# A change to a kernel

A Trainium2 kernel in raw Bass. Each change is traced through the code before it is run; then its result is given, and at the end why.

## The inputs

From the reference program:

~~~python
kernel_name = 'mk_hybrid_d2_jaxref_r8_256fc8'
~~~

The reference program's inputs, by name, type and shape:

~~~text
L0_attn_a_x: float32 [2, 1024, 128]
L0_attn_a_w_in: float32 [384, 128]
L0_attn_a_w_out: float32 [128, 128]
L0_attn_b_norm1_w: float32 [128]
L0_attn_b_norm2_w: float32 [128]
L0_attn_b_g_wq: float32 [128, 128]
L0_attn_b_g_kv_down: float32 [128, 32]
L0_attn_b_g_k_up: float32 [32, 32]
L0_attn_b_g_v_up: float32 [32, 32]
L0_attn_b_g_wo: float32 [128, 128]
L0_attn_b_l_wq: float32 [128, 128]
L0_attn_b_l_wk: float32 [128, 32]
L0_attn_b_l_wv: float32 [128, 32]
L0_attn_b_l_wo: float32 [128, 128]
L0_ffn_w_freq_real: float32 [128, 128]
L0_ffn_w_freq_imag: float32 [128, 128]
L0_ffn_bias: float32 [128]
L1_attn_a_W: float32 [128, 128]
L1_attn_a_b: float32 [128]
L1_attn_b_sf_w: float32 [128, 128]
L1_attn_b_sf_b: float32 [128]
L1_attn_b_mask: float32 [128, 128]
L1_attn_b_wq: float32 [128, 128]
L1_attn_b_bq: float32 [128]
L1_attn_b_wk: float32 [128, 128]
L1_attn_b_bk: float32 [128]
L1_attn_b_wv: float32 [128, 128]
L1_attn_b_bv: float32 [128]
L1_attn_b_wo: float32 [128, 128]
L1_attn_b_bo: float32 [128]
L1_attn_b_ff1_w: float32 [512, 128]
L1_attn_b_ff1_b: float32 [512]
L1_attn_b_ff2_w: float32 [128, 512]
L1_attn_b_ff2_b: float32 [128]
L1_attn_b_g1: float32 [128]
L1_attn_b_b1: float32 [128]
L1_attn_b_g2: float32 [128]
L1_attn_b_b2: float32 [128]
L1_attn_b_g3: float32 [128]
L1_attn_b_b3: float32 [128]
L1_ffn_input_ids: int32 [2, 64]
L1_ffn_gate_w: float32 [16, 128]
L1_ffn_gate_b: float32 [16]
L1_ffn_w13: float32 [16, 128, 128]
L1_ffn_w2: float32 [16, 128, 64]
L1_ffn_w13_s: float32 [128, 128]
L1_ffn_w2_s: float32 [128, 64]
~~~

## The kernel

This version passes the check below. Parts that the changes do not touch are left out, as marked.

~~~python
from contextlib import ExitStack
import numpy as np
import concourse.bass as bass
from concourse import mybir
F32 = mybir.dt.float32
BF16 = mybir.dt.bfloat16
BF16_NP = mybir.dt.np(BF16)
ALU = mybir.AluOpType
ACT = mybir.ActivationFunctionType
AX = mybir.AxisListType
B, S, E = 2, 1024, 128
T = B * S
CH = 512
NC = T // CH
CB = S // CH
P = 128
H, D = 16, E // 16
KVH = 4
G = 4
NG = H // G
KT = S // P
VW = 2 * D
ROWS = 9 * D
PAD = 64
SL = S + PAD
XROWS = 16
WIN_A, WIN_L = 64, 32
HB = P // 2
W_A, W_L = P + WIN_A, HB + WIN_L
NEG = -1e30
SCALE = float(1.0 / np.sqrt(np.float32(D)))
NE, INTER, TOPK = 16, 64, 4
# ... lines 33 to 37 left out
AW, AG, AL, AR = 0, 1, 2, 3
# ... lines 39 to 46 left out
    ("l_wq", 128), ("l_wqr", 128), ("l_wk", 32), ("l_wkr", 32), ("l_wv", 32), ("l_wo", 128),
    ("f_re", 128), ("f_im", 128), ("loc_w", 128),
    ("sf_w", 128), ("sf_m", 128), ("r_wq", 128), ("r_wk", 128), ("r_wv", 128), ("r_wo", 128), ("r_bv", 128),
    ("ff1", FF), ("ff2", FF), ("gate_w", NE), ("gate_b", NE),
    ("w_gate", NPAIR * 128 + INTER), ("w_up", NPAIR * 128 + INTER), ("w_down", NPAIR * 128 + 128),
]
VCOLS = ["n1", "n2", "f_b", "loc_b", "sf_b", "r_bq", "r_bk", "r_bo", "ff1_b0", "ff1_b1", "ff1_b2", "ff1_b3",
# ... lines 54 to 62 stand in the diff
    for name, n in spec:
        out[name] = (at, at + n)
        at += n
    return out, at
WAT, WN = columns(WCOLS)
CAT, CN = columns(CCOLS)
BAT, BN = columns(BCOLS)
VAT = {name: i for i, name in enumerate(VCOLS)}
def build(nc, xt, wp, vp, cp, bp, rope_q, rope_k, bias_q, bias_k, out):
    ctx = ExitStack()
    with ctx:
        def sb(name, shape, dt):
            return ctx.enter_context(nc.sbuf_tensor(name, shape, dt))
        def sem(name):
            return ctx.enter_context(nc.semaphore(name))
        x = sb("x", [P, T], F32)
        hz = sb("hz", [P, G * (S + SL) // 2], F32)
        h, z = hz[:, 0:T], hz[:, T:2 * T]
        wsb = sb("wsb", [P, WN], F32)
        vsb = sb("vsb", [P, len(VCOLS)], F32)
        csb = sb("csb", [P, CN], F32)
        bsb = sb("bsb", [P, BN], BF16)
        eps = sb("eps", [P, 6], F32)
        fm = sb("fm", [P, 128], F32)
        g_kv = sb("g_kv", [P, 2 * P + KVH * D], F32)
        rq = sb("rq", [P, G * (S + SL) // 2], F32)
        rope = rq[:, 0:2 * S].rearrange("p (k s) -> p k s", k=2)
        qd = rq[:, 2 * S:2 * S + T + WIN_L]
        nsq = sb("nsq", [P, NC, CH], F32)
        nrr = sb("nrr", [P, NC, CH], F32)
        vbuf = sb("vbuf", [P, B * KT * H * VW], F32)
        aux = sb("aux", [P, 6 * CH], F32)
        mxq = sb("mxq", [P, B, G * KT], F32)
        mxt = aux[0:G * KT, 0:4 * P].rearrange("p (k i s) -> p k i s", k=2, i=2)
        mxp = aux[0:G * KT, 4 * P:7 * P].bitcast(BF16).rearrange("p (k i s) -> p k i s", k=2, i=3)
        stf = sb("stf", [P, B * G * (S + SL) // 2], F32)
        work = sb("work", [P, 16 * CH], F32)
        stacks = []
        for room in (stf[:, 0:G * (S + SL) // 2], stf[:, G * (S + SL) // 2:], rq[:], hz[:]):
            half = room.bitcast(BF16)
# ... lines 103 to 111 stand in the diff
        kz = stf[:, 0:NG * T].rearrange("p (g t) -> p g t", g=NG)
        kn = z
        probs = work[:].rearrange("p (n h s) -> p n h s", n=4, h=G)
        half_out = [t[:].rearrange("p c s -> p (c s)") for t in (nsq, nrr)]
        guess, inverse = aux[:, 0:CH], aux[:, CH:2 * CH]
        nums = aux[:, 2 * CH:2 * CH + T]
        wbf = work[:, 0:12 * CH].bitcast(BF16).rearrange("p (t b i s) -> p t b i s", t=2, b=B, i=3)
        qf = work[:, 12 * CH:14 * CH].rearrange("p (m s) -> p m s", m=2)
        rem = work[:, 14 * CH:16 * CH].rearrange("p (m s) -> p m s", m=2)
        rope_t = work[:, 0:12 * CH].rearrange("p (m k s) -> p m k s", m=4, k=3)
# ... lines 122 to 125 left out
        moe = work[:, 0:12 * CH].rearrange("p (k m s) -> p k m s", k=6, m=2)
# ... lines 127 to 130 left out
        ffh = work[:, 0:8 * CH].rearrange("p (m k s) -> p m k s", m=2, k=4)
        ps = ctx.enter_context(nc.psum_tensor("ps", [P, 8, CH], F32))
        def bank(i):
            return ps[:, i, :]
        def two(i):
            return ps[:, i:i + 2, :].rearrange("p a s -> p (a s)")
        def w_(name, rows=P):
            a, b = WAT[name]
            return wsb[0:rows, a:b]
        def d_(name):
            return wd[:, DENSE.index(name), :]
        def by_head(cols):
# ... lines 143 to 145 left out
        def c_(name, rows=P):
            a, b = CAT[name]
            return csb[0:rows, a:b]
        def b_(name):
            a, b = BAT[name]
            return bsb[:, a:b]
        def v_(name, rows=P):
# ... lines 153 to 225 left out
        q = dict(
# ... lines 227 to 240 left out
            ex=sem("probs_by_scalar"),
# ... lines 242 to 245 left out
            oc=sem("out_copied"),
# ... lines 247 to 256 left out
        GLOBAL_COUNTS = dict(mm=8, t=8, rot=8, sq=8, var=8, ln=8, r=8, q=4, kn=4, kz=9, v=4, vf=4, sc=144, ex=144, mk=40,
                             pv=72, oc=8, sel=2, whole=3, den=2, ld=2, r0=2, u=2, rv=2, each=8, o=5)
        WINDOW_COUNTS = dict(vf=4, vg=8, sc=64, ex=64, pv=16, oc=8, sel=2, whole=3, den=2, ld=2, r0=2, u=2, rv=2,
                             each=8, o=5)
        LOCAL_COUNTS = dict(GLOBAL_COUNTS, sc=32, ex=32, mk=16, pv=16, oe=4, oc=4, o=6)
        WAS = {a: {k: sum(n.get(k, 0) for n in (WINDOW_COUNTS, GLOBAL_COUNTS, LOCAL_COUNTS)[0:a]) for k in q}
               for a in (AW, AG, AL, AR)}
        s_wd = sem("weights_by_head")
# ... lines 265 to 270 stand in the diff
        w_n = sem("max_step")
        w_l = [sem(f"max_rows_loaded{b}") for b in range(2)]
        block = ctx.enter_context(nc.Block())
        def nrm(n):
            return [
                (x, z, "ln", None, None, (s_x, None)),
# ... lines 277 to 289 left out
        N_OF = {AW: 0, AG: 3, AL: 4, AR: 10}
        TWINS = {2: (3, 1e-6, 3), 8: (9, 1e-5, 4)}
        def second(n, c):
            return 4 * n + 4 * (c // 2) + c % 2 + 1
        def first(n, c):
# ... lines 295 to 297 left out
        def first_factor(n, c):
            return 4 * n + NC + c + 1 if n == 2 else first(n, c)
# ... lines 300 to 305 left out
        EARLY = {AW: 3, AG: 3, AL: 2, AR: 3}
# ... lines 307 to 309 left out
        def part_of(a, late):
            lo, hi = (CH * EARLY[a], T) if late else (0, CH * EARLY[a])
            w = (hi - lo) // 4
            return lo, w, CH * EARLY[a] // 4 if late else 0
        def divided_up_to(a, c):
            lo, w, _ = part_of(a, 0)
# ... lines 316 to 346 left out
        PASSES = [(b, g) for b in range(B) for g in range(NG)]
        def columns_of(g, ones):
            lo = D * (g % 2) + 2 * D * (g // 2 if not ones else 1 - g // 2)
            return slice(lo, lo + D)
# ... lines 351 to 357 left out
            if len(d) == 1:
                return heads[:, :, 0:P].unsqueeze(2)
            return heads.rearrange("p h (k s) -> p h k s", s=P)[:, :, 0::d[1] // P, :]
        def slot(u):
            return 2 * ((u + 1) % 3)
        def probs_of(n):
# ... lines 364 to 375 stand in the diff
                qs, ks = stacks[k]
                sp.dma_start(qs[ROWS:ROWS + XROWS], bias_q[:, G * k:G * (k + 1), :]).then_inc(w_st[k], 16)
                sp.dma_start(ks[ROWS:ROWS + XROWS], bias_k[:, G * k:G * (k + 1), :]).then_inc(w_st[k], 16)
            def x_load(c):
                sp.dma_start(ch(x, c), xt[:, c * CH:(c + 1) * CH]).then_inc(s_x[c], 16)
            n_first = CAT["dft_c"][0]
# ... lines 382 to 389 left out
            zeros = aux[0:B * NG * 3 * D // 2, 0:G * PAD].bitcast(BF16)
            sp.dma_start(scr_k.rearrange("b g d i h s -> (b g d i h) s")[:, 0:PAD], zeros).then_inc(s_pad, 16)
# ... lines 392 to 399 left out
            def store_part(b, t, i):
                sp.wait_ge([p_1, p_2, p_3][i], 2 * (CB * b + CB - 1) + t + 1)
                if t:
                    to = scr_k[b, :, :, i].rearrange("g d h s -> (g d) h s")[:, :, PAD:SL]
# ... lines 404 to 480 left out
        def _(pool):
            def third_parts():
                for m in range(2 * NC):
                    c, t = m // 2, m % 2
                    pool.wait_ge(p_2, m + 1)
                    part = wbf[:, t, c // CB, :, (c % CB) * CH:(c % CB + 1) * CH]
                    nc.gpsimd.tensor_tensor(part[:, 2], rem[:, t], part[:, 1], ALU.subtract).then_inc(p_3, 1)
            def set_value_columns(a):
                heads_own = a in (AW, AR)
                nc.gpsimd.memset(vbuf[:, B * KT * P:], 0.0).then_inc(s_vz, 1)
                pool.wait_ge(s_vz, {AW: 1, AG: 4, AR: 7}[a])
# ... lines 492 to 517 left out
            def even_pair_numerators(a, b):
                was = WAS[a]
                pool.wait_ge(q["oc"], was["oc"] + COPIES[a] // 4 * (2 * b + 1))
                nc.gpsimd.tensor_scalar(nums[:, b * S:(b + 1) * S], half_out[0][:, b * S:(b + 1) * S],
                                        c_("part")[:, 0:1], None, ALU.mult).then_inc(q["sel"], 1)
            def relu_attention():
# ... lines 524 to 528 left out
                for n in range(NS * len(PASSES)):
# ... lines 530 to 534 left out
                    if i in MASKED:
                        pool.wait_ge(q["ex"], was["ex"] + n + 1)
                        cells = diagonal_of(probs_of(n)[:, 0:2], i)
                        nc.gpsimd.tensor_tensor(cells, cells, c_("keep").unsqueeze(1).unsqueeze(1)
                                                .broadcast_to(list(cells.shape)), ALU.mult).then_inc(q["mk"], 1)
# ... lines 540 to 548 left out
            nc.gpsimd.memset(aux[:, 0:G * PAD], 0.0).then_inc(s_zero, 1)
# ... lines 550 to 556 left out
            for name in DENSE:
                if name in ("l_wk", "l_wkr"):
                    src = shared_key(w_(name))
                else:
                    src = w_(name).rearrange("p (g d h) -> p h g d", g=NG, d=D)
                nc.gpsimd.tensor_copy(by_head(d_(name)), src).then_inc(s_wd, 1)
# ... lines 563 to 569 left out
            for c in range(NC):
                pool.wait_ge(n_r, first_factor(2, c))
                pool.wait_ge(n_z, first(2, c))
# ... lines 573 to 581 left out
            for v in range(B * KT):
# ... lines 583 to 585 left out
                nc.gpsimd.tensor_tensor(blk, blk, c_("offdiag"), ALU.mult).then_inc(l_p, 1)
# ... lines 587 to 590 left out
        def _(act):
            def hidden_factor(n, c):
                act.wait_ge(n_ln, first(n, c))
                nc.scalar.activation(nsq[:, c], nsq[:, c], ACT.Exp, scale=-0.5).then_inc(n_r, 1)
            def norm(n):
                src, _, kind, _, _, _ = nrm(n)
                for c in range(NC):
# ... lines 598 to 600 left out
                    else:
                        wait_source(act, n, c)
                        nc.scalar.activation(nsq[:, c], ch(src, c), ACT.Square).then_inc(n_sq, 1)
                if n in TWINS:
                    _, e2, at = TWINS[n]
                    for c0 in range(0, NC, 2):
                        for c in (c0, c0 + 1):
                            act.wait_ge(n_var, squared_up_to(n, c))
                            nc.scalar.activation(nrr[:, c], bank(4 + c), ACT.Ln, scale=1.0 + e2,
                                                 bias=eps[:, at:at + 1]).then_inc(n_ln, 1)
                            act.wait_ge(n_ln, second(n, c))
                            nc.scalar.activation(nrr[:, c], nrr[:, c], ACT.Exp, scale=-0.5).then_inc(n_r, 1)
# ... lines 613 to 619 left out
                for c in range(NC):
# ... lines 621 to 624 left out
                    nc.scalar.activation(nrr[:, c], nrr[:, c], ACT.Exp, scale=-0.5).then_inc(n_r, 1)
            def parts():
                def part(m, n):
                    c, t = m // 2, m % 2
                    return wbf[:, t, c // CB, n, (c % CB) * CH:(c % CB + 1) * CH]
                for m in range(2 * NC + 1):
                    if m < 2 * NC:
                        act.wait_ge(p_f, m + 1)
                        nc.scalar.activation(part(m, 0), qf[:, m % 2], ACT.Copy).then_inc(p_1, 1)
                    if m:
                        act.wait_ge(p_r1, m)
                        nc.scalar.activation(part(m - 1, 1), rem[:, (m - 1) % 2], ACT.Copy).then_inc(p_2, 1)
            def reciprocal_guess(a, late):
                was, (_, w, at) = WAS[a], part_of(a, late)
                act.wait_ge(q["den"], was["den"] + late + 1)
                bias = {"bias": eps[:, 2:3]} if a == AR else {}
                own = guess[:, at:at + w]
                nc.scalar.activation(own, bank(DEN_BANK[a][late])[:, 0:w], ACT.Ln, **bias).then_inc(q["ld"], 1)
                act.wait_ge(q["ld"], was["ld"] + late + 1)
                nc.scalar.activation(own, own, ACT.Exp, scale=-1.0).then_inc(q["r0"], 1)
            def window_soft():
                for i in range(3):
                    act.wait_ge(s_sq[i], 16)
                for b in range(B):
                    act.wait_ge(s_scr[b], 16 * (6 if b else 3))
                def copy_half(k, half):
# ... lines 651 to 670 stand in the diff
            def normed_heads(a):
                was = WAS[a]
                for m in range(2 * NC + 1):
                    if m < 2 * NC:
                        rt_ = rope_t[:, m % 4]
                        act.wait_ge(q["rot"], was["rot"] + m + 1)
                        nc.scalar.activation(rt_[:, 1], rt_[:, 0], ACT.Square).then_inc(q["sq"], 1)
                    if m:
# ... lines 679 to 686 left out
                        nc.scalar.activation(rt_[:, 2], rt_[:, 2], ACT.Exp, scale=-0.5).then_inc(q["r"], 1)
                    if m and m % 2 == 0:
# ... lines 689 to 691 left out
                        for g in range(NG):
                            ins = nc.scalar.activation(
                                vq[:, 4 * c:4 * c + 4, g // 2, g % 2, columns_of(g, False)],
                                bank(6 + c % 2)[:, 0:4 * KVH * D].rearrange("p (t g d) -> p t g d", t=4, g=NG)
                                [:, :, g], ACT.Copy)
# ... lines 697 to 708 left out
            def global_soft():
                was = WAS[AG]
                for n in range(NS * len(PASSES)):
                    rotated_consumed(AG, n)
                    for k in range(2):
# ... lines 714 to 716 left out
                        nc.scalar.activation(probs_of(n)[:, 2 * k:2 * k + 2].rearrange("p h s -> p (h s)"),
                                             two(slot(2 * n + k)), ACT.Exp, scale=SCALE).then_inc(q["ex"], 1)
# ... lines 719 to 721 left out
                nc.scalar.activation(half_out[g // 2][:, b * S + CH:(b + 1) * S], bank(7), ACT.Copy)\
                    .then_inc(q["oc"], 1)
                reciprocal_guess(AG, 1)
            def local_soft():
                was = WAS[AL]
                def copy_even(k):
# ... lines 728 to 732 left out
                    nc.scalar.activation(to[:, :, W_L:P], two(6).rearrange("p (t s) -> p t s", s=P)[:, :, W_L:P],
                                         ACT.Copy).then_inc(q["oe"], 1)
                for n in range(2 * len(PASSES)):
                    rotated_consumed(AL, n)
                    for k in range(2):
# ... lines 738 to 741 left out
                        nc.scalar.activation(probs_of(n)[:, 2 * k:2 * k + 2, 0:w],
                                             ps[:, 2 * k:2 * k + 2, 0:w], ACT.Exp, scale=SCALE).then_inc(q["ex"], 1)
# ... lines 744 to 757 left out
            def relu_soft():
                was = WAS[AR]
                def copy_half(k, half):
                    b, g = PASSES[k]
                    act.wait_ge(q["pv"], was["pv"] + NS * k + LAST[half] + 1)
                    nc.scalar.activation(half_out[g // 2][:, b * S + half * CH:b * S + (half + 1) * CH],
                                         bank(6 + half), ACT.Copy).then_inc(q["oc"], 1)
                for n in range(NS * len(PASSES)):
# ... lines 766 to 769 left out
                    nc.scalar.activation(probs_of(n)[:, 0:2].rearrange("p h s -> p (h s)"),
                                         two(slot(2 * n)), ACT.Relu, scale=SCALE).then_inc(q["ex"], 1)
# ... lines 772 to 778 left out
            def loc_end():
                def copy_numerators(c):
                    act.wait_ge(l_pv, B * KT)
                    nc.scalar.activation(ch(nums, c), bank(4 + c), ACT.Copy).then_inc(d_n, 1)
# ... lines 783 to 786 left out
                nc.scalar.activation(guess, guess, ACT.Exp, scale=-1.0).then_inc(d_0, 1)
                for c in range(1, NC):
                    copy_numerators(c)
            def moe_layer(i):
# ... lines 791 to 793 left out
                for a in range(AHEAD):
# ... lines 795 to 799 left out
                    nc.scalar.activation(moe[:, 4, a % 2], bank(2 + a % 2), ACT.Copy).then_inc(e_a, 1)
# ... lines 801 to 830 left out
            for v in range(B * KT):
# ... lines 832 to 838 left out
                nc.scalar.activation(work[:, (4 + v % 2) * S:(5 + v % 2) * S],
                                     work[:, (2 + v % 2) * S:(3 + v % 2) * S], ACT.Exp).then_inc(l_e, 1)
# ... lines 841 to 861 left out
        def _(dve):
# ... lines 863 to 868 left out
            nc.vector.memzero(ps[:, 6:8, :]).then_inc(s_set, 1)
            def norm(n):
                src, dst, kind, g, b, _ = nrm(n)
                if n in TWINS:
                    _, to, _, g, b, _ = nrm(TWINS[n][0])
                    for c0 in range(0, NC, 2):
# ... lines 875 to 883 left out
                        for c in (c0, c0 + 1):
                            if n == 2:
                                nc.vector.tensor_copy(ch(dst, c), bank(c)).then_inc(n_z, 1)
                                continue
                            dve.wait_ge(n_r, first_factor(n, c))
                            nc.vector.tensor_tensor(ch(dst, c), bank(c), nsq[:, c], ALU.mult).then_inc(n_z, 1)
                    return
                for c in range(NC):
# ... lines 892 to 896 left out
                    elif g is None:
                        nc.vector.tensor_tensor(ch(dst, c), bank(c), nrr[:, c], ALU.mult).then_inc(n_z, 1)
                    else:
# ... lines 900 to 902 left out
                        nc.vector.tensor_scalar(ch(dst, c), ch(dst, c), v_(b), None, ALU.add).then_inc(n_z, 1)
            def residual(u, dst, c, bias=None, src=None):
                dve.wait_ge(s_lin, outputs(u, c))
                if u == U_SF:
                    dve.wait_ge(n_z, first(8, c))
# ... lines 908 to 921 left out
                nc.vector.tensor_tensor(ch(x, c), ch(x, c), ch(h, c), ALU.add).then_inc(s_res, 1)
            def parts():
# ... lines 924 to 929 left out
                def rest(m):
# ... lines 931 to 936 left out
                    part = wbf[:, t, c // CB, 0, (c % CB) * CH:(c % CB + 1) * CH]
                    nc.vector.tensor_tensor(rem[:, t], qf[:, t], part, ALU.subtract).then_inc(p_r1, 1)
# ... lines 939 to 948 left out
            def window_maxima():
                def step(k):
# ... lines 951 to 955 left out
                    nc.vector.tensor_scalar(top, bank(4)[0:G * KT, 0:P], -1.0, None, ALU.mult).then_inc(w_n, 1)
                    dve.wait_ge(w_n, n + 1)
                    nc.vector.tensor_copy(mxp[:, k % 2, 0], top).then_inc(w_c, 1)
                    dve.wait_ge(w_c, k + 1)
                    nc.vector.tensor_tensor(mxt[:, k % 2, 1], top, mxp[:, k % 2, 0], ALU.subtract).then_inc(w_n, 1)
                    dve.wait_ge(w_n, n + 2)
                    nc.vector.tensor_copy(mxp[:, k % 2, 1], mxt[:, k % 2, 1]).then_inc(w_n, 1)
# ... lines 963 to 988 stand in the diff
                was = WAS[a]
                def first_group_keys(c):
                    dve.wait_ge(q["kn"], was["kn"] + c + 1)
                    nc.vector.tensor_scalar(kz[:, 0, c * CH:(c + 1) * CH], ch(kn, c), group_mask(0), None, ALU.mult)\
                        .then_inc(q["kz"], 1)
                dve.wait_ge(s_rope, 16 * a)
                for m in range(2 * NC):
                    if m < 2 * NC:
                        c, rt_ = m // 2, rope_t[:, m % 4]
                        cols = slice((c % CB) * CH, (c % CB + 1) * CH)
# ... lines 999 to 1002 left out
                        nc.vector.tensor_tensor(rt_[:, 0], bank(pair(a, m)), rope[:, 0, cols], ALU.mult)
                        nc.vector.tensor_tensor(rt_[:, 1], bank(pair(a, m) + 1), rope[:, 1, cols], ALU.mult)\
                            .then_inc(q["t"], 1)
                        dve.wait_ge(q["t"], was["t"] + m + 1)
                        nc.vector.tensor_tensor(rt_[:, 0], rt_[:, 0], rt_[:, 1], ALU.add).then_inc(q["rot"], 1)
# ... lines 1008 to 1015 left out
            def global_attention():
                was = WAS[AG]
                def copy_half(k, half):
                    b, g = PASSES[k]
                    if k == 1:
                        dve.wait_ge(s_h, NC)
                    dve.wait_ge(q["pv"], was["pv"] + NS * k + LAST[half] + 1)
                    nc.vector.tensor_copy(half_out[g // 2][:, b * S + half * CH:b * S + (half + 1) * CH],
                                          bank(6 + half)).then_inc(q["oc"], 1)
                for n in range(NS * len(PASSES)):
# ... lines 1026 to 1030 left out
                    if i in MASKED:
                        dve.wait_ge(q["ex"], was["ex"] + 2 * n + 2)
                        cells = diagonal_of(probs_of(n), i)
                        nc.vector.tensor_tensor(cells, cells, c_("keep").unsqueeze(1).unsqueeze(1)
                                                .broadcast_to(list(cells.shape)), ALU.mult).then_inc(q["mk"], 1)
# ... lines 1036 to 1039 left out
            def local_attention():
                was = WAS[AL]
                band = c_("band").unsqueeze(1).unsqueeze(1).broadcast_to([P, G, 4, W_L])
                def add_odd(k):
# ... lines 1044 to 1046 left out
                    nc.vector.tensor_tensor(to[:, :, 0:W_L - HB],
                                            two(6)[:, HB:S].rearrange("p (t s) -> p t s", s=HB)[:, :, 0:W_L - HB],
                                            to[:, :, 0:W_L - HB], ALU.add).then_inc(q["oc"], 1)
                for n in range(2 * len(PASSES)):
                    dve.wait_ge(q["ex"], was["ex"] + 2 * n + 2)
                    cells = probs_of(n)[:, :, 0:4 * W_L].rearrange("p h (t s) -> p h t s", t=4)
                    nc.vector.tensor_tensor(cells, cells, band, ALU.mult).then_inc(q["mk"], 1)
# ... lines 1054 to 1060 left out
            def relu_heads():
                was = WAS[AR]
                for c in range(NC):
                    dve.wait_ge(q["mm"], was["mm"] + 2 * c + 2)
                    nc.vector.tensor_scalar(kz[:, 0, c * CH:(c + 1) * CH], bank(4 + c), rb[:, 1:2], group_mask(0),
                                            ALU.add, ALU.mult).then_inc(q["kz"], 1)
                bv = w_("r_bv")
                for c in range(NC):
                    dve.wait_ge(q["v"], was["v"] + c + 1)
                    nc.vector.tensor_tensor(vd[:, 4 * c:4 * c + 4], bank(c).rearrange("p (t e) -> p t e", t=4),
                                            bv.unsqueeze(1).broadcast_to([P, 4, P]), ALU.add).then_inc(q["vf"], 1)
            def relu_attention():
                was = WAS[AR]
                for n in range(NS * len(PASSES)):
# ... lines 1075 to 1078 left out
                    src = ps[:, slot(2 * n + 1):slot(2 * n + 1) + 2, :]
# ... lines 1080 to 1085 left out
                    lo = P if d else 0
                    hi = d[1] if len(d) == 2 else CH
# ... lines 1088 to 1096 left out
            def odd_pair_numerators(a, cols):
                nc.vector.scalar_tensor_tensor(out=nums[:, cols], in0=half_out[1][:, cols], scalar=c_("part")[:, 1:2],
                                               in1=nums[:, cols], op0=ALU.mult, op1=ALU.add).then_inc(q["whole"], 1)
            def first_numerators(a):
                was = WAS[a]
                dve.wait_ge(q["sel"], was["sel"] + 1)
                dve.wait_ge(q["oc"], was["oc"] + COPIES[a] // 2)
                odd_pair_numerators(a, slice(0, S))
            def late_numerators(a, c):
                was = WAS[a]
                dve.wait_ge(q["sel"], was["sel"] + 2)
                dve.wait_ge(q["oc"], was["oc"] + (COPIES[a] if a == AL else COPIES[a] - NC + c + 1))
                odd_pair_numerators(a, slice(c * CH, (c + 1) * CH))
            def attention_end(a, u, dst, bias=None):
                was = WAS[a]
                def reciprocal_of(late):
                    _, w, at = part_of(a, late)
# ... lines 1114 to 1122 left out
                    nc.vector.scalar_tensor_tensor(out=to, in0=to, scalar=-2.0, in1=own,
                                                   op0=ALU.add, op1=ALU.mult).then_inc(q["rv"], 1)
                def divide(late, j, n):
                    lo, w, _ = part_of(a, late)
                    cols = nums[:, lo + w * j:lo + w * (j + n)]
                    dve.wait_ge(q["each"], was["each"] + 4 * late + j + n)
                    dve.wait_ge(q["whole"], was["whole"] + max(1, -(-(lo + w * (j + n)) // CH) - 1))
# ... lines 1130 to 1238 left out
            for k in range(2):
                dve.wait_ge(s_fa, k + 1)
                nc.vector.tensor_copy(nsq[:, k, 0:128], ps[:, k, 0:128]).then_inc(s_fb, 1)
            dve.wait_ge(s_fa, 3)
            nc.vector.tensor_copy(fm[:], ps[:, 2, 0:128]).then_inc(s_fb, 1)
# ... lines 1244 to 1247 left out
            nc.vector.tensor_copy(g_kv[:, 2 * P:], ps[:, 3, 64:96]).then_inc(s_fb, 1)
            dve.wait_ge(s_fa, 5)
            nc.vector.tensor_copy(rb[:], ps[:, 4, 0:2]).then_inc(s_fb, 1)
# ... lines 1251 to 1279 left out
            for v in range(B * KT + 1):
# ... lines 1281 to 1288 left out
                if v:
# ... lines 1290 to 1292 left out
                    wt = work[:, (4 + u % 2) * S:(5 + u % 2) * S]
                    dve.wait_ge(l_p, u + 1)
                    if u % KT == 0:
                        nc.vector.tensor_copy(acc, wt).then_inc(l_acc, 1)
                    else:
                        dve.wait_ge(l_acc, u)
                        nc.vector.tensor_tensor(acc, acc, wt, ALU.add).then_inc(l_acc, 1)
            dve.wait_ge(d_0, 1)
            nc.vector.scalar_tensor_tensor(out=inverse, in0=bank(0), scalar=1e-7, in1=guess,
                                           op0=ALU.add, op1=ALU.mult).then_inc(d_u, 1)
            dve.wait_ge(d_u, 1)
            nc.vector.scalar_tensor_tensor(out=inverse, in0=inverse, scalar=-2.0, in1=guess,
                                           op0=ALU.add, op1=ALU.mult).then_inc(d_v, 1)
            for c in range(NC):
# ... lines 1307 to 1310 left out
                nc.vector.tensor_tensor(ch(x, c), ch(x, c), ch(nums, c), ALU.add).then_inc(s_res, 1)
# ... lines 1312 to 1326 left out
        def _(pe):
            def mm(o, l, r, start=True, stop=True):
                return nc.tensor.matmul(o, l, r, start=start, stop=stop, skip_group_check=True)
            def norm(n):
                src, _, kind, _, _, _ = nrm(n)
                if kind == "ln":
                    for c in range(NC):
                        wait_source(pe, n, c)
                        mm(bank(c), c_("center"), ch(src, c)).then_inc(n_cen, 1)
                for c in range(NC):
                    pe.wait_ge(n_sq, squared_up_to(n, c))
                    mm(bank(4 + c), c_("mean"), nsq[:, c]).then_inc(n_var, 1)
# ... lines 1339 to 1352 left out
            def window_attention():
                rows = ROWS + XROWS
                pe.wait_ge(p_f, 2 * NC)
                pe.wait_ge(q["vf"], NC)
                def max_unit(m):
                    k, u = m // MAX_UNITS, m % MAX_UNITS
                    if u == 0:
                        pe.wait_ge(w_st[k % 4], stack_loads(k))
                        if k:
                            pe.wait_ge(w_n, 4 * (k - 1) + 1)
# ... lines 1363 to 1376 stand in the diff
                    nc.tensor.transpose(bank(4)[0:G * KT, 0:P], mxq[:, k % 2, :], c_("ident")).then_inc(w_t, 1)
                def score_unit(n):
                    k, st, hd = n // KT, n % KT // G, n % G
                    if n % KT == 0:
                        pe.wait_ge(w_l[k % 2], 48 * (k // 2 + 1))
# ... lines 1382 to 1395 stand in the diff
                    pe.wait_ge(q["ex"], KT * k + G * (st + 1))
                    if st == 0:
                        pe.wait_ge(q["vg"], k + 1)
                        if k and g % 2 == 0:
# ... lines 1400 to 1415 stand in the diff
                transposed_maxima(0)
                for m in range(MAX_UNITS, MAX_AHEAD):
                    max_unit(m)
                for n in range(KT * len(PASSES)):
                    k, i = n // KT, n % KT
# ... lines 1421 to 1429 stand in the diff
                        values(k, 0)
                pe.wait_ge(q["ex"], KT * len(PASSES) - 1)
                denominators(AW, 0)
                values(len(PASSES) - 1, 1)
            def normed_heads(a):
                was, n = WAS[a], N_OF[a]
# ... lines 1436 to 1442 left out
                for m in range(2 * NC + 1):
                    c = m // 2
                    if m < 2 * NC:
                        if m % 2 == 0:
                            pe.wait_ge(n_z, normed(n, c))
                        if a == AG and m < 3:
                            if m == 0:
                                pe.wait_ge(n_ln, first(n - 1, 1))
                            else:
                                pe.wait_ge(n_z, first(n - 1, 2 * m - 1))
# ... lines 1453 to 1459 left out
                    if m and m % 2 == 0:
                        v = c - 1
                        if v < 2:
                            pe.wait_ge(n_z, first(n - 1, 2 + v) if a == AG else 4 * n + 3 + v)
# ... lines 1464 to 1466 left out
                    if m:
                        pe.wait_ge(q["sq"], was["sq"] + m)
                        mm(bank(pair(a, m - 1)), c_("head"), rope_t[:, (m - 1) % 4, 1]).then_inc(q["var"], 1)
# ... lines 1470 to 1484 left out
            def causal_attention(a):
# ... lines 1486 to 1489 left out
                def scores(n):
# ... lines 1491 to 1495 left out
                    for pair in range(2):
# ... lines 1497 to 1499 left out
                        if u >= 3:
# ... lines 1501 to 1503 left out
                            else:
                                pe.wait_ge(q["ex"], was["ex"] + u - 2)
                        for t, q0, w, off in SETS[i]:
                            for hd in (2 * pair, 2 * pair + 1):
                                rows = slice(32 * hd, 32 * hd + 32)
                                for half in range(2):
                                    at = b * S + t * P + HB * half
# ... lines 1511 to 1513 left out
                def values(n):
                    b, g, i = set_of(n)
                    if a == AR:
                        pe.wait_ge(q["ex"], was["ex"] + n + 1)
# ... lines 1518 to 1520 left out
                    else:
                        pe.wait_ge(q["ex"], was["ex"] + 2 * n + 2)
# ... lines 1523 to 1526 left out
                    if n >= NS and g % 2 == 0 and i < 2:
                        pe.wait_ge(q["oc"], was["oc"] + n // NS // 2 * 2 - 1 + i)
# ... lines 1529 to 1541 left out
            def local_attention():
                was = WAS[AL]
                pe.wait_ge(s_set, 5)
                def scores(n):
# ... lines 1546 to 1550 left out
                    for pair in range(2):
# ... lines 1552 to 1554 left out
                        else:
                            pe.wait_ge(q["ex"], was["ex"] + u - 1)
                        for j in range(4):
                            k0 = b * S + (4 * (n % 2) + j) * P
                            for half in range(2):
                                at = k0 + HB * half
                                for hd in (2 * pair, 2 * pair + 1):
                                    rows = slice(32 * hd, 32 * hd + 32)
# ... lines 1563 to 1565 left out
                def values(n):
# ... lines 1567 to 1571 left out
                    if n % 4 == 0 and n:
                        pe.wait_ge(q["oc"], was["oc"] + n // 4)
                    for j in range(4):
                        t = 4 * (n % 2) + j
                        for half in range(2):
# ... lines 1577 to 1579 left out
                            for lo, hi in ((q0, cut), (cut, q1)):
                                if lo == hi:
                                    continue
                                first = g % 2 == 0 and (lo in (0, HB, CH))
# ... lines 1584 to 1589 left out
                for n in range(2 * len(PASSES) + 2):
# ... lines 1591 to 1594 left out
                    if n == 2 * len(PASSES):
                        pe.wait_ge(q["ex"], was["ex"] + 4 * len(PASSES) - 1)
                        denominators(AL, 0)
            def denominators(a, late):
                was, o, (lo, w, _) = WAS[a], bank(DEN_BANK[a][late]), part_of(a, late)
                if late:
                    pe.wait_ge(q["oc"], was["oc"] + COPIES[a])
                else:
                    pe.wait_ge(q["oc"], was["oc"] + (2 if a == AL else 7))
# ... lines 1604 to 1608 left out
            def attention_end(a, wo):
                was = WAS[a]
                def on_rows(late):
                    _, w, at = part_of(a, late)
                    pe.wait_ge(q["rv"], was["rv"] + late + 1)
                    for j in range(4):
                        mm(bank(4 * late + j)[:, 0:w], c_("per_head")[32 * j:32 * j + 32],
                           inverse[32 * j:32 * j + 32, at:at + w]).then_inc(q["each"], 1)
# ... lines 1617 to 1630 left out
            def linear(u, n, lhs):
                for c in range(NC):
                    pe.wait_ge(n_z, normed(n, c))
                    if n - 1 in TWINS:
                        pe.wait_ge(n_ln, first(n - 1, c))
                    mm(bank(4 + c), lhs, ch(z, c)).then_inc(s_lin, 1)
            def moe_layer(i, n):
# ... lines 1638 to 1655 left out
                def shared_down(c):
                    rows = slice(INTER * (c % 2), INTER * (c % 2 + 1))
# ... lines 1658 to 1667 left out
                def spread(c, j):
# ... lines 1669 to 1671 left out
                    mm(bank(spread_bank(c, j)), b_("spread")[:, j * P:(j + 1) * P], ch(comb, c)).then_inc(m_gu, 1)
# ... lines 1673 to 1706 left out
            mm(ps[:, 0, 0:128], w_("f_im"), c_("dft_s"), False, True).then_inc(s_fa, 1)
            mm(ps[:, 1, 0:128], w_("f_im"), c_("dft_c"), True, False)
            mm(ps[:, 1, 0:128], w_("f_re"), c_("dft_ns"), False, True).then_inc(s_fa, 1)
            pe.wait_ge(s_fb, 2)
            mm(ps[:, 2, 0:128], nsq[:, 0, 0:128], c_("idft_c"), True, False)
            mm(ps[:, 2, 0:128], nsq[:, 1, 0:128], c_("idft_ns"), False, True).then_inc(s_fa, 1)
            a0 = WAT["g_kup"][0]
            mm(ps[:, 3, 0:96], w_("g_kvd", 32), wsb[0:32, a0:a0 + 96]).then_inc(s_fa, 1)
            mm(ps[:, 4, 0:2], c_("by_head"), vsb[:, VAT["r_bq"]:VAT["r_bq"] + 2]).then_inc(s_fa, 1)
# ... lines 1716 to 1767 left out
            for c in range(NC):
                mm(bank(c), c_("first_row")[32 * c:32 * c + 32], inverse[32 * c:32 * c + 32]).then_inc(d_r, 1)
# ... lines 1770 to 1792 left out
def bf16_parts(v):
    out, rest = [], v.astype(np.float32)
    for _ in range(3):
        part = rest.astype(BF16_NP)
        out.append(part)
        rest = rest - part.astype(np.float32)
    return out
def float_constants():
    c = np.zeros((P, CN), np.float32)
    def put(name, v):
        a, b = CAT[name]
        c[0:v.shape[0], a:b] = v
    i = np.arange(P)
# ... lines 1806 to 1811 left out
    put("ident", np.eye(P))
# ... lines 1813 to 1815 left out
    put("by_head", i[:, None] == (i % (D * G) % D * G + i // (D * G) + i % (D * G) // D * D * G)[None, :])
    put("head", (i[:, None] // D == i[None, :] // D) / D)
    den, each, dense = np.zeros((2, P, 32)), np.zeros((P, P)), np.zeros((P, P))
    for hd in range(G):
        for g in range(NG):
            k, gg, j = g // 2, g % 2, NG * hd + g
            den[k, 32 * hd + 2 * D * (1 - k) + D * gg, [j, j + 16]] = 1.0
            rows = 32 * hd + D * g + np.arange(D)
            for lane in range(NC):
                each[32 * lane + j, rows] = -1.0
            dense[(g * G + hd) * D + np.arange(D), rows] = 1.0
    put("sel_d", np.concatenate(list(den), axis=1))
# ... lines 1828 to 1835 stand in the diff
    put("keep_s", keep * np.float32(SCALE))
    ahead = np.arange(W_L)[None, :] - i[:, None] % HB
    put("band", (ahead >= 0) & (ahead < WIN_L))
    put("group", i[:, None] // D % NG == np.arange(NG)[None, :])
    put("offdiag", 1.0 - np.eye(P))
    dist = np.abs(np.arange(P * (2 * KT - 1))[None, :] - P * (KT - 1) - i[:, None]).astype(np.float32)
    near = np.float32(1.0) / (dist + np.float32(1e-7)) * (dist != 0).astype(np.float32)
    put("near", near)
    return c
def bfloat_constants():
    c = np.zeros((P, BN), np.float32)
    def put(name, v):
        a, b = BAT[name]
# ... lines 1849 to 1859 stand in the diff
            spread[32 * part + e, e // 2, e % 2, :] = 1.0
    put("spread", spread.reshape(P, -1))
    return c.astype(BF16_NP)
def rope_tables():
    q = np.zeros((2, 2, P, S), np.float32)
    for n, base in enumerate((1000000.0, 10000.0)):
        inv = np.float32(1.0) / np.float32(base) ** (np.arange(0, D, 2, dtype=np.float32) / np.float32(D))
        f = np.arange(S, dtype=np.float32)[:, None] * inv.astype(np.float32)[None, :]
# ... lines 1868 to 1873 left out
def window_bias():
    slope = np.exp2(-(np.arange(H, dtype=np.float32) + 1.0) * 8.0 / H).astype(np.float32)
# ... lines 1876 to 1878 left out
    t = np.arange(S)
    lo, odd = t % P, (t // P) % 2
    for i in range(3):
        ci = c[i].astype(np.float32)[:, None]
        q[i], k[i, :, PAD:] = lo[None], ci
        q[3 + i], k[3 + i, :, PAD:] = ci, -lo[None]
        q[6 + i], k[6 + i, :, PAD:] = P * odd[None], ci * (1 - odd)[None]
        q[9 + i], k[9 + i, :, PAD:] = P * (1 - odd)[None], ci * odd[None]
    q[12] = 1.0
    k[12, :, 0:PAD] = NEG
    k[13:16, :, PAD:] = 1.0
    return q.astype(BF16_NP), k.astype(BF16_NP)
def kernel(**inputs):
# ... lines 1892 to 1899 left out
    def put(name, a):
        lo, hi = WAT[name]
        w[0:a.shape[0], lo:hi] = a
# ... lines 1903 to 1937 left out
    lo, hi = WAT["w_down"]
# ... lines 1939 to 1957 left out
    args = [nc.dram_tensor(n, a.shape, mybir.dt.from_np(a.dtype), kind="ExternalInput").ap()
            for n, a in arrays.items()]
    args.append(nc.dram_tensor("out_x", (E, T), F32, kind="ExternalOutput").ap())
# ... lines 1961 to 1963 left out
~~~

## The check

Each version is built for the chip and then run in the instruction-level simulator with its race detector on. The run must end, and the outputs must be finite and agree with the reference within bounds. A version can fail by a data race, a semaphore race, a deadlock, NaN or inf, wrong values, a read of memory that it has not written, or a refusal by the build. The simulator fills memory that was never written with NaN and refuses most reads of bytes that still belong to an earlier tile. The race detector takes semaphore waits and drains, with what follows from them, as order. Queue order serves between TensorE's matmuls and transposes, except in the row-tile case below; on another engine it does not order a compute instruction's write after an earlier compute instruction's read, whatever the distance. It also counts as data races, when nothing orders them, two engines on one PSUM bank and 32-partition quadrant, reads included; two matmuls from different row tiles of one tiling mode into one bank and quadrant; and two Pool instructions in which different Q7 cores both read or both write the same 16 partitions, the cores being counted from each operand's start partition. A wait on an engine's compute instruction covers its earlier compute instructions. Most reads of SBUF or PSUM bytes last written under another tensor's name are refused, padding included.

## Change 1, to the kernel above

~~~diff
--- before.py
+++ after.py
@@ -54,9 +54,9 @@
          "ff2_b", "g1", "b1", "g2", "b2", "g3", "b3"]
 CCOLS = [("center", 128), ("mean", 128), ("dft_c", 128), ("dft_s", 128), ("dft_ns", 128), ("idft_c", 128), ("idft_ns", 128), ("ident", 128),
          ("ones", 128), ("head", 128), ("offdiag", 128),
-         ("sel_d", 2 * 32), ("per_head", P), ("first_row", P), ("dense", P), ("part", 2), ("band_q", W_A), ("by_head", P), ("keep", P), ("keep_s", P), ("band", W_L), ("group", G),
+         ("sel_d", 2 * 32), ("per_head", P), ("first_row", P), ("dense", P), ("part", 2), ("by_head", P), ("keep", P), ("keep_s", P), ("band", W_L), ("group", G),
          ("near", P * (2 * KT - 1))]
-BCOLS = [("ident", 128), ("band_q", 2 * W_A), ("band_a", 2 * W_A),
+BCOLS = [("ident", 128), ("band_a", 4 * P),
          ("spread", NPAIR * 128)]
 def columns(spec):
     at, out = 0, {}
@@ -103,9 +103,8 @@
             stacks.append((half[:, 0:G * S].rearrange("p (g s) -> p g s", g=G),
                            half[:, G * S:].rearrange("p (g s) -> p g s", g=G)))
         rb = sb("rb", [P, 2], F32)
-        masked = sb("masked", [P, 2, 2, W_A], BF16)
         wd = sb("wd", [P, len(DENSE), P], F32)
-        prob = work[:].rearrange("p (s g w) -> p s g w", s=2, g=G)
+        prob = work[:, 0:2 * G * CH].rearrange("p (s g w) -> p s g w", s=2, g=G)
         vd = vbuf[:, 0:B * KT * P].rearrange("p (t e) -> p t e", t=B * KT)
         vq = vbuf[:, B * KT * P:].rearrange("p (t r g c) -> p t r g c", t=B * KT, r=2, g=2)
         vr = vbuf[:, B * KT * P:].rearrange("p (k t h c) -> p k t h c", k=2, t=KT, h=G)
@@ -265,6 +264,7 @@
         s_vz = sem("value_columns_set")
         w_st = [sem(f"win_stack_loaded{i}") for i in range(4)]
         w_s = sem("max_scores")
+        w_oc = sem("win_out_copied")
         w_m = sem("max_taken")
         w_t = sem("max_transposed")
         w_c = sem("max_copied")
@@ -364,12 +364,10 @@
             return probs[:, (n + 3) % 4]
         def set_of(i):
             return PASSES[i // NS] + (i % NS,)
-        def masked_by_vector(u):
-            return u % 2 == 1
         def stack_loads(k):
             return 16 * (8 + 7 * (k // 4))
-        MAX_UNITS = 2 * KT
-        MAX_AHEAD = 3 * KT
+        MAX_UNITS = KT
+        MAX_AHEAD = 3 * KT // 2
         @block.sync
         def _(sp):
             def constant_rows(k):
@@ -651,20 +649,17 @@
                     b, g = PASSES[k]
                     act.wait_ge(q["pv"], 2 * k + 1 + half)
                     nc.scalar.activation(half_out[g // 2][:, b * S + half * CH:b * S + (half + 1) * CH],
-                                         bank(6 + half), ACT.Copy).then_inc(q["oc"], 1)
+                                         bank(6 + half), ACT.Copy).then_inc(w_oc, 1)
                 for n in range(KT * len(PASSES)):
                     k, st, hd = n // KT, n % KT // G, n % G
                     act.wait_ge(q["sc"], n + 1)
                     if k and hd == 0:
                         act.wait_ge(q["pv"], 2 * k - 1 + st)
-                    src = ps[:, 2 * (n % 2):2 * (n % 2) + 2, 0:2 * W_A]
-                    dst = prob[:, st, hd].rearrange("p (a s) -> p a s", a=2)[:, :, 0:2 * W_A]
-                    nc.scalar.activation(dst, src, ACT.Exp, scale=SCALE).then_inc(q["ex"], 1)
+                    nc.scalar.activation(prob[:, st, hd], bank(n % 2), ACT.Exp, scale=SCALE).then_inc(q["ex"], 1)
+                    if k % 2 and n % KT == 6:
+                        copy_half(k, 0)
                     if k and k % 2 == 0 and n % KT == 2:
-                        copy_half(k - 1, 0)
                         copy_half(k - 1, 1)
-                    if n == KT * len(PASSES) - 2:
-                        copy_half(k, 0)
                 reciprocal_guess(AW, 0)
                 copy_half(len(PASSES) - 1, 1)
                 reciprocal_guess(AW, 1)
@@ -963,26 +958,29 @@
                     dve.wait_ge(w_n, n + 3)
                     nc.vector.tensor_tensor(mxp[:, k % 2, 2], mxt[:, k % 2, 1], mxp[:, k % 2, 1], ALU.subtract)\
                         .then_inc(w_n, 1)
+                def add_half(k, half):
+                    b, g = PASSES[k]
+                    dve.wait_ge(w_oc, k + half)
+                    lo = 0 if half else HB
+                    cols = half_out[g // 2][:, b * S + half * CH + lo:b * S + (half + 1) * CH]
+                    nc.vector.tensor_tensor(cols, bank(2 + half)[:, lo:CH], cols, ALU.add).then_inc(q["oc"], 1)
                 for m in range(MAX_UNITS * len(PASSES)):
                     k, u = m // MAX_UNITS, m % MAX_UNITS
                     dve.wait_ge(w_s, m + 1)
-                    if masked_by_vector(u):
-                        if m >= 4:
-                            dve.wait_ge(w_m, m - 3)
-                        for j in range(2):
-                            ins = nc.vector.tensor_tensor_reduce(
-                                out=masked[:, (m // 2) % 2, j], in0=bank(4 + m % 2)[:, j * W_A:(j + 1) * W_A],
-                                in1=c_("band_q"), scale=1.0, scalar=NEG, op0=ALU.add, op1=ALU.max,
-                                accum_out=mxq[:, k % 2, 2 * u + j:2 * u + j + 1])
-                        ins.then_inc(w_m, 1)
-                    else:
-                        nc.vector.tensor_reduce(mxq[:, k % 2, 2 * u:2 * u + 2],
-                                                bank(4 + m % 2)[:, 0:2 * W_A].rearrange("p (t s) -> p t s", t=2),
-                                                AX.X, ALU.max).then_inc(w_m, 1)
+                    nc.vector.tensor_reduce(mxq[:, k % 2, 4 * u:4 * u + 4],
+                                            bank(4 + m % 2).rearrange("p (t s) -> p t s", t=4),
+                                            AX.X, ALU.max).then_inc(w_m, 1)
                     if u == MAX_UNITS - 1:
                         step(k)
-                    if k == len(PASSES) - 1 and u == KT:
+                    n = m - MAX_AHEAD
+                    if n > 0 and n // KT % 2 == 1 and n % KT == 5:
+                        add_half(n // KT, 0)
+                    if n > KT and n // KT % 2 == 0 and n % KT == 1:
+                        add_half(n // KT - 1, 1)
+                    if k == len(PASSES) - 1 and u == KT // 2:
                         first_numerators(AW)
+                for half in range(2):
+                    add_half(len(PASSES) - 1, half)
             def group_mask(g):
                 return c_("group")[:, g:g + 1]
             def normed_heads(a):
@@ -1363,14 +1361,14 @@
                     if m >= 2:
                         pe.wait_ge(w_m, m - 1)
                     qs, ks = stacks[k % 4]
-                    o, hd = bank(4 + m % 2), u // 4
-                    alone = masked_by_vector(u)
-                    if not alone:
-                        mm(o[:, 0:2 * W_A], b_("ident"), b_("band_q"), True, False)
-                    for j in range(2):
-                        t = 2 * (u % 4) + j
-                        ins = mm(o[:, j * W_A:(j + 1) * W_A], qs[0:rows, hd, t * P:(t + 1) * P],
-                                 ks[0:rows, hd, t * P:t * P + W_A], alone, alone or j == 1)
+                    o, hd = bank(4 + m % 2), u // 2
+                    mm(o, b_("ident"), b_("band_a"), True, False)
+                    for j in range(4):
+                        t = 4 * (u % 2) + j
+                        for half in range(2):
+                            at = t * P + half * HB
+                            ins = mm(o[half * HB:(half + 1) * HB, j * P:(j + 1) * P], qs[0:rows, hd, at:at + HB],
+                                     ks[0:rows, hd, at:at + P], False, j == 3)
                     ins.then_inc(w_s, 1)
                 def transposed_maxima(k):
                     pe.wait_ge(w_m, MAX_UNITS * (k + 1))
@@ -1382,14 +1380,14 @@
                     if n >= 2:
                         pe.wait_ge(q["ex"], n - 1)
                     qs, ks = stacks[k % 4]
-                    for half in range(2):
-                        o = bank(2 * (n % 2) + half)
-                        mm(o[:, 0:2 * W_A], b_("ident"), b_("band_a"), True, False)
-                        for j in range(2):
-                            t = 4 * st + 2 * half + j
-                            wt = min(W_A, S - t * P)
-                            ins = mm(o[:, j * W_A:j * W_A + wt], ks[0:rows, hd, PAD + t * P:PAD + (t + 1) * P],
-                                     qs[0:rows, hd, t * P:t * P + wt], False, j == 1)
+                    o = bank(n % 2)
+                    mm(o, b_("ident"), b_("band_a"), True, False)
+                    for j in range(4):
+                        for half in range(2):
+                            at = (4 * st + j) * P + half * HB
+                            w = min(P, S - at)
+                            ins = mm(o[half * HB:(half + 1) * HB, j * P:j * P + w],
+                                     ks[0:rows, hd, PAD + at:PAD + at + HB], qs[0:rows, hd, at:at + w], False, j == 3)
                     ins.then_inc(q["sc"], 1)
                 def values(k, st):
                     b, g = PASSES[k]
@@ -1400,16 +1398,18 @@
                             pe.wait_ge(q["oc"], k)
                     for j in range(4):
                         t = 4 * st + j
-                        cuts = [(t * P, min(t * P + W_A, (t // 4 + 1) * CH))]
-                        if t == 3:
-                            cuts.append((CH, t * P + W_A))
-                        for lo, hi in cuts:
-                            first = g % 2 == 0 and lo in (0, CH) and t in (0, 3)
-                            for hd in range(G):
-                                ins = mm(two(6)[32 * hd:32 * hd + 32, lo:hi], vr[:, g % 2, t, hd],
-                                         prob[:, st, hd].rearrange("p (a s) -> p a s", a=2)
-                                         [:, j // 2, (j % 2) * W_A + lo - t * P:(j % 2) * W_A + hi - t * P],
-                                         first, False)
+                        for half in range(2):
+                            rows = slice(half * HB, (half + 1) * HB)
+                            at = t * P + half * HB
+                            end = min(at + P, S)
+                            mid = min(end, (at // CH + 1) * CH)
+                            for lo, hi in ((at, mid), (mid, end)):
+                                if lo == hi:
+                                    continue
+                                first = g % 2 == 0 and lo in (half * HB, CH)
+                                for hd in range(G):
+                                    ins = mm(two(6 - 4 * half)[32 * hd:32 * hd + 32, lo:hi], vr[rows, g % 2, t, hd],
+                                             prob[rows, st, hd, j * P + lo - at:j * P + hi - at], first, False)
                     ins.then_inc(q["pv"], 1)
                 for m in range(MAX_UNITS):
                     max_unit(m)
@@ -1421,9 +1421,8 @@
                     score_unit(n)
                     if i == G and k + 1 < len(PASSES):
                         transposed_maxima(k + 1)
-                    for m in range(MAX_AHEAD + 2 * n, MAX_AHEAD + 2 * n + 2):
-                        if m < MAX_UNITS * len(PASSES):
-                            max_unit(m)
+                    if MAX_AHEAD + n < MAX_UNITS * len(PASSES):
+                        max_unit(MAX_AHEAD + n)
                     if i == 1 and k:
                         values(k - 1, 1)
                     if i == 5:
@@ -1828,8 +1827,6 @@
     put("per_head", each)
     put("first_row", -1.0 * np.repeat(i[:, None] % 32 == 0, P, axis=1))
     put("dense", dense)
-    w = np.arange(W_A)[None, :] - i[:, None] - PAD
-    put("band_q", np.where((w <= 0) & (w >= -WIN_A), 0.0, NEG))
     put("part", np.stack([i % 32 < 16, i % 32 >= 16], axis=1))
     keep = (i[None, :] >= i[:, None]).astype(np.float32)
     put("keep", keep)
@@ -1849,11 +1846,9 @@
         c[0:v.shape[0], a:b] = v
     i = np.arange(P)[:, None]
     put("ident", np.eye(P))
-    w = np.arange(W_A)[None, :]
-    ok = (i - w + PAD >= 0) & (i - w + PAD <= WIN_A)
-    put("band_q", np.tile(np.where(ok, 0.0, NEG), (1, 2)))
-    ok = (w - i >= 0) & (w - i <= WIN_A)
-    put("band_a", np.tile(np.where(ok, 0.0, NEG), (1, 2)))
+    w = np.arange(P)[None, :]
+    ok = (w - i % HB >= 0) & (w - i % HB <= WIN_A)
+    put("band_a", np.tile(np.where(ok, 0.0, NEG), (1, 4)))
     spread = np.zeros((P, NPAIR, 2, INTER), np.float32)
     for e in range(NE):
         for part in range(3):
~~~

### Trace

1. Hunks in order.
- Columns: fp32 `band_q` removed; bf16 `band_q` removed; `band_a` becomes 4*128 = 512 columns.
- `masked` removed; `prob` becomes `work[:, 0:4096]` as [2, 4, 512].
- Semaphore `w_oc` added.
- `masked_by_vector` removed; `MAX_UNITS` 16 to 8, `MAX_AHEAD` 24 to 12.
- ACT: exp reads `bank(n % 2)`; `copy_half` increments `w_oc` at new places.
- DVE: `add_half` added, which increments `q["oc"]`; one four-way max per unit.
- PE maxima and PE scores: mask on every unit, 64-row halves.
- PE values: half 0 to banks 6,7, half 1 to banks 2,3.
- PE loop: one max unit per score unit. Host constants follow.

2. Mask. Is one `band_a` right for both uses? Scores: row `half*64+i'` is key `at+i'`, column w is query `at+w`, so query minus key is `w - i'`, allowed in 0..64. Maxima: row is query `at+i'`, column c reads padded key `at+c`, which is key `at+c-64`; the difference `i'-c+64` lies in 0..64 exactly when `c-i'` lies in 0..64. The condition is the same, and `w - i % HB` gives it. The largest `at` is 960, and 960+128 = 1088 = SL. In bounds.

3. Max columns. `4*u+j` with `hd=u//2`, `t=4*(u%2)+j` is `8*hd+t`: u=0 gives 0..3, u=3 gives 12..15, u=7 gives 28..31. All 32 columns of `mxq` are written with the old meaning.

4. PSUM bits in scores and maxima. `mm(o, b_("ident"), b_("band_a"), True, False)` covers 128 partitions × 512 columns, one bank. It clears and sets every bit, so the later `False` matmuls add. The halves have contraction rows 0:88 from partition 0, so they share one row tile and differ in column tile, which the Trainium skill (PSUM) permits in one bank. For t=7, half 1, w=64; the remaining columns hold mask only, finite after exp, and values stops at 1024.

5. Values. Contraction rows 0:64 and 64:128 are different row tiles; do they meet in a bank? `two(6 - 4 * half)` sends them to 6,7 and 2,3, so no. Starts on even g: half 0 has t=0 at lo=0 (bank 6) and t=4 at lo=512 (bank 7). Half 1 has t=0 at 64 (bank 2); t=3 is cut into 448:512 and 512:576, the latter starting bank 3; t=7 is 960:1024. Each bank is started once per head quadrant, before its other writes, and the odd g accumulates. Bank 2 columns 0:64 stay unwritten; `lo = 0 if half else HB` reads 64:512 of bank 2 and 0:512 of bank 3. The unwritten columns are skipped.

6. Is bank 2 complete at `add_half(k,0)`? It waits `w_oc >= k`; ACT's copy before it waited `pv >= 2k+1`, so `values(k,0)` is finished. `values(k,1)` starts at 512 for half 0 and 576 for half 1, touching only banks 7 and 3. ACT reads bank 6 and DVE bank 2 meanwhile; no bank is shared. Half 1 has `pv >= 2k+2` through `w_oc >= k+1`.

7. Reuse by the next pair. `values(2,0)` has `pe.wait_ge(q["oc"], k)` = 2: both adds of pass 1, each after its copy. That releases all four banks. k=4 and 6 need 4 and 6.

8. Counts. ACT copies: (1,0) after exp 14, (1,1) after 18, (3,0) after 30, ... (7,0) after 62, (7,1) after the loop: eight. DVE adds: n=13, 17, 29, 33, 45, 49, then two after the loop: eight, in the same order, and waits 1..8 match `k + half`. `oc` still ends at 8, now raised only by DVE in this phase.

9. Deadlock around DVE m=25, `add_half(1,0)`. Its reduce has already made `w_m` 26. PE n=13 issues `max_unit(25)` and `values(1,0)` (ex >= 12); n=14 waits ex >= 13 and `max_unit(26)` waits w_m >= 25. ACT does exp 14, then pv >= 3 is met, and `w_oc` rises. At m=29: PE n=17 issues `values(1,1)`; n=18 needs w_m >= 29, already 30; ACT copies after exp 18. `values(2,0)` at n=21 then finds oc = 2. No cycle.

10. Transposes. At n=8k+4 PE has issued units through 8k+15, exactly the `8*(k+2)` that `transposed_maxima(k+1)` awaits. Unit 8k+16, the next user of bank 4, waits `w_n >= 4*(k+1)+1`, DVE's first read of the transposed bank. Units 8..11 come after transpose 0. Closed.

11. End. PE waits ex >= 63, then denominators need oc >= 7: DVE `add_half(7,0)` follows ACT's copy after exp 62, which needs pv >= 15 from n=61. DVE then waits w_oc >= 8; ACT takes the guess after `den`, then copies after pv >= 16, which PE supplies by `values(7,1)`. The chain moves. `first_numerators` at m=60 needs oc >= 4, reached at m=45, and sel 1 at oc 2.

12. `DEN_BANK` is in left-out lines. The old wait ex >= 63 freed banks 0,1 only; now it frees bank 0, with bank 1 possibly under exp 63. The printed lines do not decide between them, so a residual risk remains. `on_rows(0)` on banks 0..3 waits `rv`, incremented by DVE after `add_half(7,1)`, so bank 3 is free.

13. Same-engine neighbours. `add_half` has one PSUM input and one SBUF input, in place over columns ordered by `w_oc`; DVE's later reads wait on `oc`. Exp overwrites `prob` only after `pv >= 2k-1+st`. The new `prob` is a subset of the old region. `mxq` slot reuse depends on the transposes, whose DVE wait is left out but unchanged. ACT's first copy to `nsq` comes after scores that followed PE's `p_f` wait.

14. Weighing. Mask, coverage, counts and waits agree. The riskiest new access is DVE reading banks 2,3 beside PE's accumulation; `dve.wait_ge(w_oc, k + half)` and PE's `oc >= k` close it. The unseen denominator bank is the remaining doubt. The forecast is a pass.

Verdict before the run: it passes the check (chance of passing: 82 in 100).

### Result

The version passed the check. It also gave the right result on a Trainium2 chip.

## Why change 1 passed

A near version deadlocked:

~~~text
DeadlockException: Deadlock detected!
simulate(): machine quiescent with 65 timeline(s) still parked — deadlock:
  core 0 I-197: parked on SemWait { wait: SyncWait { sync_type: semaphore, id: 175, ant_name: Some("rope_products"), wait_mode: sem_ge_imm, wait_value: Some(8), wait_reg: None }, receive_overhead_ns: 0 }
  core 0 I-2654: parked on SemWait { wait: SyncWait { sync_type: semaphore, id: 195, ant_name: Some("numerators_whole"), wait_mode: sem_ge_imm, wait_value: Some(3), wait_reg: None }, receive_overhead_ns: 7 }
[cut]
~~~

From that version to this one:

~~~diff
--- before.py
+++ after.py
@@ -978,4 +978,6 @@
                     if n > KT and n // KT % 2 == 0 and n % KT == 1:
                         add_half(n // KT - 1, 1)
+                    if k == len(PASSES) - 1 and u == KT // 2:
+                        first_numerators(AW)
                 for half in range(2):
                     add_half(len(PASSES) - 1, half)
~~~

The easiest place to break was the one call that feeds `q["whole"]` early. `MAX_UNITS` falls from `2 * KT` = 16 to `KT` = 8, so `u` runs 0 to 7 and the old test `u == KT` could never be true. The new `if k == len(PASSES) - 1 and u == KT // 2:` fires at u = 4, m = 60. There `first_numerators(AW)` needs `sel` 1 and, with 8 copies, `oc` 4; `add_half(3, 1)` at m = 45 has already made `oc` 4.

The near version lacks exactly those two lines. `WINDOW_COUNTS` gives `whole=3`: one increment from the first call, the rest likely from `late_numerators` for columns 2 and 3. Without the first call the count stops at 2, while `divide` for the last columns waits for `max(1, 4 - 1)` = 3. The message shows I-2654 parked on `numerators_whole` at 3, likely that DVE wait. `rope_products` at 8 is likely downstream: DVE raises `q["t"]` only later, in `normed_heads`.

The rule, a semaphore must receive every increment its wait counts, comes from the code and the message.

The trace in hindsight. The forecast was right. Step 11 decided it: it places `first_numerators` at m = 60 and recounts as `oc` 4 at m = 45 and `sel` 1 at `oc` 2; steps 8 and 9 supply the chain. It did not count `whole`, the semaphore the near version starves. Step 12 rested on the left-out `DEN_BANK`; the pass settles that doubt for the simulator, and the correct chip run agrees. Step 13 leaned on left-out lines for the `mxq` reuse and for the last readers of `nsq`. Step 11 took 8 for the unprinted `COPIES[AW]`.

To carry over. When a change shrinks a loop's unit count, check that every call hung on a particular index still fires once, and that its increment still reaches the total the later waits count.
